# Retiming of the between-phase stage slots (`BETWEEN`) for one token group in the adaLN attention and MoE kernel

A Trainium2 kernel in raw Bass, reviewed for correctness before it was run.

## The reference

~~~python
import numpy as np
import jax
import jax.numpy as jnp
def _softmax(x, axis=-1):
    return jax.nn.softmax(x, axis=axis)
def _gelu(x):
    return jax.nn.gelu(x, approximate=True)
def _silu(x):
    return jax.nn.silu(x)
def _sigmoid(x):
    return jax.nn.sigmoid(x)
def _layernorm(x, axis=-1, eps=1e-05):
    m = jnp.mean(x, axis=axis, keepdims=True)
    v = jnp.var(x, axis=axis, keepdims=True)
    return (x - m) / jnp.sqrt(v + eps)
def _scatter_add(tgt, idx, src, axis=0):
    return tgt.at[idx].add(src)
def _segment_sum(src, seg, n):
    return jax.ops.segment_sum(src, seg, n)
kernel_name = 'mk_adaln_d1_jaxref_r8_efa4a6'
def setup_inputs(seed: int=0):
    np.random.seed(seed)
    _w = jnp.asarray
    def _L0_attn_setup():
        import jax, jax.numpy as jnp
        import numpy as np
        HEADS = 16
        DIM_HEAD = 128
        SCALE = 16.0
        EPS = 1e-05
        def _layernorm(x, g):
            mu = jnp.mean(x, axis=-1, keepdims=True)
            var = jnp.mean((x - mu) ** 2, axis=-1, keepdims=True)
            return (x - mu) * jax.lax.rsqrt(var + EPS) * g
        def _l2norm(t):
            return t * jax.lax.rsqrt(jnp.sum(t * t, axis=-1, keepdims=True) + 1e-12)
        key = jax.random.key(seed)
        ks = jax.random.split(key, 5)
        B, N, dim = (2, 256, 256)
        hidden = HEADS * DIM_HEAD
        x = jax.random.normal(ks[0], (B, N, dim), dtype=jnp.float32)
        g_norm = jnp.ones((dim,), dtype=jnp.float32)
        Wq = jax.random.normal(ks[1], (dim, hidden), dtype=jnp.float32) * dim ** (-0.5)
        Wkv = jax.random.normal(ks[2], (dim, 2 * DIM_HEAD), dtype=jnp.float32) * dim ** (-0.5)
        Wout = jax.random.normal(ks[3], (hidden, dim), dtype=jnp.float32) * hidden ** (-0.5)
        g_out = jnp.ones((dim,), dtype=jnp.float32)
        return {'x': x, 'g_norm': g_norm, 'Wq': Wq, 'Wkv': Wkv, 'Wout': Wout, 'g_out': g_out}
    _L0_attn_in = _L0_attn_setup()
    def _L0_ffn_setup():
        import jax, jax.numpy as jnp
        import numpy as np
        H = 256
        I = 176
        E = 8
        K = 2
        B, S = (4, 256)
        def _moe(x, router_w, w1, w2):
            b, s, h = x.shape
            xf = x.reshape(-1, h)
            T = xf.shape[0]
            logits = xf @ router_w.T
            topk_vals, topk_idx = jax.lax.top_k(logits, K)
            topk_w = jax.nn.softmax(topk_vals, axis=-1)
            exp_id = topk_idx.reshape(-1)
            exp_w = topk_w.reshape(-1)
            order = jnp.argsort(exp_id)
            x_sorted = xf[order // K]
            counts = jnp.bincount(exp_id, length=E).astype(jnp.int32)
            y1 = jax.lax.ragged_dot(x_sorted, jnp.swapaxes(w1, 1, 2), counts)
            gate, up = jnp.split(y1, 2, axis=-1)
            y_act = jax.nn.silu(gate) * up
            y2 = jax.lax.ragged_dot(y_act, jnp.swapaxes(w2, 1, 2), counts)
            inv = jnp.argsort(order)
            y_pairs = y2[inv] * exp_w[:, None]
            y = y_pairs.reshape(T, K, h).sum(axis=1)
            return y.reshape(b, s, h)
        key = jax.random.key(seed)
        k1, k2, k3, k4 = jax.random.split(key, 4)
        x = jax.random.normal(k1, (B, S, H), dtype=jnp.float32)
        router_w = jax.random.normal(k2, (E, H), dtype=jnp.float32) * 0.02
        w1 = jax.random.normal(k3, (E, 2 * I, H), dtype=jnp.float32) * 0.02
        w2 = jax.random.normal(k4, (E, H, I), dtype=jnp.float32) * 0.02
        return {'x': x, 'router_w': router_w, 'w1': w1, 'w2': w2}
    _L0_ffn_in = _L0_ffn_setup()
    _L0_c = _w((lambda *s: np.random.randn(*s).astype(np.float32) * 0.05)(2, 256))
    _L0_wmod = _w((lambda *s: np.random.randn(*s).astype(np.float32) * 0.05)(256, 6 * 256) * 256 ** (-0.5))
    _d = {'L0_attn_x': _L0_attn_in['x'], 'L0_attn_g_norm': _L0_attn_in['g_norm'], 'L0_attn_Wq': _L0_attn_in['Wq'], 'L0_attn_Wkv': _L0_attn_in['Wkv'], 'L0_attn_Wout': _L0_attn_in['Wout'], 'L0_attn_g_out': _L0_attn_in['g_out'], 'L0_ffn_router_w': _L0_ffn_in['router_w'], 'L0_ffn_w1': _L0_ffn_in['w1'], 'L0_ffn_w2': _L0_ffn_in['w2'], 'L0_c': _L0_c, 'L0_wmod': _L0_wmod}
    _x0 = _d['L0_attn_x']
    _d['L0_attn_x'] = jax.random.normal(jax.random.fold_in(jax.random.key(seed), 1), (2, 1024, 256), dtype=_x0.dtype)
    del _x0
    return _d
def reference(L0_attn_x, L0_attn_g_norm, L0_attn_Wq, L0_attn_Wkv, L0_attn_Wout, L0_attn_g_out, L0_ffn_router_w, L0_ffn_w1, L0_ffn_w2, L0_c, L0_wmod):
    def _L0_attn_ref(x, g_norm, Wq, Wkv, Wout, g_out):
        import jax, jax.numpy as jnp
        import numpy as np
        HEADS = 16
        DIM_HEAD = 128
        SCALE = 16.0
        EPS = 1e-05
        def _layernorm(x, g):
            mu = jnp.mean(x, axis=-1, keepdims=True)
            var = jnp.mean((x - mu) ** 2, axis=-1, keepdims=True)
            return (x - mu) * jax.lax.rsqrt(var + EPS) * g
        def _l2norm(t):
            return t * jax.lax.rsqrt(jnp.sum(t * t, axis=-1, keepdims=True) + 1e-12)
        B, N, dim = x.shape
        xn = _layernorm(x, g_norm)
        q = xn @ Wq
        kv = xn @ Wkv
        k, v = (kv[..., :DIM_HEAD], kv[..., DIM_HEAD:])
        q = q.reshape(B, N, HEADS, DIM_HEAD).transpose(0, 2, 1, 3)
        q = q * SCALE
        q = _l2norm(q)
        k = _l2norm(k)
        s = jnp.sqrt(SCALE).astype(x.dtype)
        q = q * s
        k = k * s
        sim = jnp.einsum('bhid,bjd->bhij', q, k)
        attn = jax.nn.softmax(sim.astype(jnp.float32), axis=-1).astype(sim.dtype)
        out = jnp.einsum('bhij,bjd->bhid', attn, v)
        out = out.transpose(0, 2, 1, 3).reshape(B, N, HEADS * DIM_HEAD)
        out = out @ Wout
        return _layernorm(out, g_out)
    def _L0_ffn_ref(x, router_w, w1, w2):
        import jax, jax.numpy as jnp
        import numpy as np
        H = 256
        I = 176
        E = 8
        K = 2
        B, S = (4, 256)
        def _moe(x, router_w, w1, w2):
            b, s, h = x.shape
            xf = x.reshape(-1, h)
            T = xf.shape[0]
            logits = xf @ router_w.T
            topk_vals, topk_idx = jax.lax.top_k(logits, K)
            topk_w = jax.nn.softmax(topk_vals, axis=-1)
            exp_id = topk_idx.reshape(-1)
            exp_w = topk_w.reshape(-1)
            order = jnp.argsort(exp_id)
            x_sorted = xf[order // K]
            counts = jnp.bincount(exp_id, length=E).astype(jnp.int32)
            y1 = jax.lax.ragged_dot(x_sorted, jnp.swapaxes(w1, 1, 2), counts)
            gate, up = jnp.split(y1, 2, axis=-1)
            y_act = jax.nn.silu(gate) * up
            y2 = jax.lax.ragged_dot(y_act, jnp.swapaxes(w2, 1, 2), counts)
            inv = jnp.argsort(order)
            y_pairs = y2[inv] * exp_w[:, None]
            y = y_pairs.reshape(T, K, h).sum(axis=1)
            return y.reshape(b, s, h)
        return _moe(x, router_w, w1, w2)
    x = L0_attn_x
    mod = (_silu(L0_c) @ L0_wmod).reshape(L0_c.shape[0], 6, 1, -1)
    sa, ca, ga, sb, cb, gb = (mod[:, 0], mod[:, 1], mod[:, 2], mod[:, 3], mod[:, 4], mod[:, 5])
    ga = (2 * (ga >= 0) - 1) * jnp.maximum(jnp.abs(ga), 0.25)
    gb = (2 * (gb >= 0) - 1) * jnp.maximum(jnp.abs(gb), 0.25)
    h = _layernorm(x, axis=-1) * (1 + ca) + sa
    x = x + ga * _L0_attn_ref(h, L0_attn_g_norm, L0_attn_Wq, L0_attn_Wkv, L0_attn_Wout, L0_attn_g_out)
    h = _layernorm(x, axis=-1) * (1 + cb) + sb
    x = x + gb * _L0_ffn_ref(h, L0_ffn_router_w, L0_ffn_w1, L0_ffn_w2)
    return x
_drawn_inputs = setup_inputs
def setup_inputs(seed=0):
    import zlib
    import numpy as np
    out = dict(_drawn_inputs(seed))
    spreads = {'L0_attn_g_norm': (1.0, 0.2), 'L0_attn_g_out': (1.0, 0.2)}
    factors = {'L0_ffn_router_w': 8.0, 'L0_ffn_w1': 8.0, 'L0_ffn_w2': 8.0}
    for name, (base, spread) in spreads.items():
        noise = np.random.default_rng([zlib.crc32(name.encode()), seed]).standard_normal(out[name].shape)
        drawn = base * np.exp(spread * noise) if base else spread * noise
        out[name] = jnp.asarray(drawn.astype(out[name].dtype))
    for name, factor in factors.items():
        out[name] = (out[name] * factor).astype(out[name].dtype)
    return out
~~~

## The kernel before

This version passed the check below.

Parts that the change does not touch are left out, as marked.

~~~python
from contextlib import ExitStack
import numpy as np
import concourse.bass as bass
from concourse import mybir
P = 128
BANK = 512
B, N, D = 2, 1024, 256
EPS_LN = 1e-5
EPS_Q = 1e-12 / 256.0
EPS_K = 1e-12
POOL_CONSTANTS = (-0.5, 1.5, EPS_LN, EPS_K, EPS_Q)
KC = D // P
HEADS, DH = 16, 128
PAIRS = HEADS // 2
NT = N // P
CH = N // BANK
STEPS = 2 * NT
ITERS = B * PAIRS
E, TOPK, INNER = 8, 2, 176
ROWS = E * INNER
RT = ROWS // P
GROUPS = B * N // BANK
GT = BANK // P
TILE = 2 * KC * P + D
SMALL = P + 1 + E
SHIFT, SCALE, GATE = 0, 1, 2
# ... lines 27 to 29 left out
ALU = mybir.AluOpType
ACT = mybir.ActivationFunctionType
AX = mybir.AxisListType
HI, LO = 0, 1
PASSES = ((LO, HI), (HI, HI), (HI, LO))
def shape_constants():
# ... lines 36 to 40 left out
    experts = np.tile(np.arange(E, dtype=np.float32), (P, 1))
    return np.concatenate([np.eye(P, dtype=np.float32), not_hi, experts, select], axis=1)
def adaln_block(nc, x, g_norm, wq, wkv, wout, g_out, router, experts_w, cond, wmod,
                consts, out):
    ctx = ExitStack()
    with ctx:
        def sb(name, shape, dt=F32, where=ctx):
            return where.enter_context(nc.sbuf_tensor(name, shape, dt))
        def sem(name):
            return ctx.enter_context(nc.semaphore(name))
# ... lines 51 to 59 left out
        LNS = 4 * GROUPS
# ... lines 61 to 138 left out
        pS = ctx.enter_context(nc.psum_tensor("pS", [P, 2, CH, BANK], F32))
        pO = ctx.enter_context(nc.psum_tensor("pO", [P, CH, BANK], F32))
        pX = ctx.enter_context(nc.psum_tensor("pX", [P, BANK], F32))
        pY = ctx.enter_context(nc.psum_tensor("pY", [P, BANK], F32))
        select_dram = nc.dram_tensor("select_dram", [2 * E, ROWS], F32, kind="Internal").ap()
# ... lines 144 to 909 left out
            def scores(b, s):
                h, j = (s // NT) % 2, s % NT
                for p, (a, m) in enumerate(PASSES):
                    for c in range(CH):
                        mm = pe.matmul(pS[:, s % 2, c, :], kT[b][:, a, j * P:(j + 1) * P], qT[:, h, m, c * BANK:(c + 1) * BANK],
                                       start=(p == 0), stop=(p == 2))
                mm.then_inc(scores_ready, 1)
            def weighted_values(it, b, s, fresh):
                j = s % NT
                pe.wait_ge(phi_ready, step(it, s) + 1)
                def part(p, a, m, c):
                    if m == LO:
                        pe.wait_ge(plo_ready, step(it, s) + 1)
                    moving = phi[:, s % 4, :] if m == HI else plo[:, s % 2, :]
                    return pe.matmul(pO[:, c, :], v[b][:, a, j, :], moving[:, c * BANK:(c + 1) * BANK],
                                     start=(j == 0 and p == 0), stop=(j == NT - 1 and p == 2))
                passes = list(enumerate(PASSES))
                if j:
                    for p, (a, m) in passes:
                        for c in range(CH):
                            mm = part(p, a, m, c)
                else:
                    for c in range(CH):
                        if not fresh:
                            pe.wait_ge(o_lo_ready, CH * (2 * it + s // NT - 1) + c + 1)
                        for p, (a, m) in passes:
                            mm = part(p, a, m, c)
                mm.then_inc(pv_done, 1)
            def sums(head, parity, c, free):
                pe.wait_ge(psum_added, 7 * (head + 1))
                if free:
                    pe.wait_ge(y_bank_free, y_job(head, c) - 1)
                for t in range(GT):
                    at = (GT * c + t) * P
                    mm = pe.transpose(pY[:, t * P:(t + 1) * P], psums[:, parity, at:at + P], ident)
                mm.then_inc(y_job_ready, 1)
            def project_out(head, k, parity, split):
                pe.wait_ge(y_bank_free, y_job(head, k + 1))
                if k == 0:
                    pe.wait_ge(o_lo_ready, CH * (head + 1))
                    pe.wait_ge(wout_lo_ready, split)
                for i in range(2):
                    t = 2 * k + i
                    for p, (a, m) in enumerate(PASSES):
                        mm = pe.matmul(pY[:, i * D:(i + 1) * D], oT[:, a, t * P:(t + 1) * P], wout_sb[:, parity, m, :], start=(p == 0), stop=(p == 2))
                mm.then_inc(y_job_ready, 1)
            pe.wait_ge(first_t_lo, 4)
            scores(0, 0)
            def between(slot):
                for g in range(GROUPS):
                    stage = stage_of(g, slot)
                    if stage in TRANSPOSES:
                        k = TRANSPOSES.index(stage)
                        pe.wait_ge(modulated, 2 * GROUPS + 4 * g + 4)
                        pe.wait_ge(x_out, 2 * (between_job(g, k) - 1))
                        for t in range(GT):
                            mm = pe.transpose(pX[:, t * P:(t + 1) * P], z[:, t, k * P:(k + 1) * P], ident)
                        mm.then_inc(x_job_ready, 1)
                    if stage == "logits":
                        pe.wait_ge(x_out, 2 * between_job(g, 1))
                        pe.wait_ge(router_lo, 1)
                        for p, (a, m) in enumerate(PASSES):
                            for c in range(KC):
                                mm = pe.matmul(pX[0:E, :], router_sb[:, a, c, :], xT[g // 2][:, m, c, (g % 2) * BANK:(g % 2 + 1) * BANK],
                                               start=(p == 0 and c == 0), stop=(p == 2 and c == KC - 1))
                        mm.then_inc(x_job_ready, 1)
                    if stage == "top_two":
                        pe.wait_ge(x_out, 2 * between_job(g, 2))
                        for t in range(GT):
                            mm = pe.transpose(pX[:, t * E:(t + 1) * E], logits_T[:, t * P:(t + 1) * P], ident[0:E, 0:E])
                        mm.then_inc(x_job_ready, 1)
                    if stage == "route_t":
                        pe.wait_ge(route_ready, g + 1)
                        pe.wait_ge(x_out, 2 * between_job(g, 3))
                        for t in range(GT):
                            mm = pe.transpose(pX[0:2 * E, t * P:(t + 1) * P], route[:, t, :], ident)
                        mm.then_inc(x_job_ready, 1)
            def up(n, parts=(0, 1)):
                g, t = n // RT, n % RT
                if n >= 2:
                    pe.wait_ge(u_done, n - 1)
                if g == 0:
                    pe.wait_ge(elo_ready, t + 1)
                if t == 0:
                    pe.wait_ge(x_out, 2 * between_job(g, 1))
                for u in parts:
                    for p, (a, m) in enumerate(PASSES):
                        for c in range(KC):
                            at = (KC * u + c) * P
                            mm = pe.matmul(pS[:, n % 2, u, :], experts_back[:, RT - 1 - t, a, at:at + P],
                                           xT[g // 2][:, m, c, (g % 2) * BANK:(g % 2 + 1) * BANK],
                                           start=(p == 0 and c == 0), stop=(p == 2 and c == KC - 1))
                if parts[-1] == 1:
                    mm.then_inc(gu_ready, 1)
            def routing(n):
                g, t = n // RT, n % RT
                if t == 0:
                    pe.wait_ge(x_out, 2 * between_job(g, 4))
                if n:
                    pe.wait_ge(a_done, n)
                else:
                    pe.wait_ge(select_in, 16)
                    pe.wait_ge(y_bank_free, y_job(2 * ITERS - 1, 5))
                pe.matmul(pY[:, :], select[:, t * P:(t + 1) * P], rT[:, g % 2, :], start=True, stop=True).then_inc(cw_ready, 1)
            def down(n):
                g, t = n // RT, n % RT
                pe.wait_ge(alo_done, n + 1)
                if t == 0 and g:
                    pe.wait_ge(o_mul, g)
                for i in range(GT):
                    for p, (a, m) in enumerate(PASSES):
                        w = (act_hi, act_lo)[a][:, n % 2, i * P:(i + 1) * P]
                        mm = pe.matmul(pO[:, i // 2, (i % 2) * D:(i % 2 + 1) * D], w, experts_back[:, RT - 1 - t, m, 2 * KC * P:TILE],
                                       start=(t == 0 and p == 0 and i % 2 == 0), stop=(t == RT - 1 and p == 2), skip_group_check=True)
                mm.then_inc(down_done, 1)
            def bank_x(it, b, jobs, name):
                k, job = int(name[-1]), x_job(it, b, jobs, name)
                q_batch = 1 if jobs is TURN else b
                if name[:-1] == "B":
                    transpose_head(1, k, job)
                if name[:-1] == "A":
                    pe.wait_ge(qn_ready, q_job(next_q(it, b, jobs), 2 * k + 1))
                    transpose_head(0, k, job)
                if name[:-1] == "KT":
                    pe.wait_ge(qn_ready, q_job(PAIRS - 1, 2 * k + 1))
                    transpose_head(0, k, job)
                if name[:-1] == "KV":
                    project(k, 1, wkv_sb, job)
                if name[:-1] == "Q":
                    if k == 0:
                        pe.wait_ge(wq_lo_ready, it + 2)
                    project(k, q_batch, wq_sb, job)
                if name[:-1] == "N":
                    pe.wait_ge(normed, GT * (ln_second(2 + it) + 1))
                    pe.wait_ge(x_out, 2 * (job - 1))
                    for t in range(GT):
                        mm = pe.transpose(pX[:, t * P:(t + 1) * P], z[:, t, k * P:(k + 1) * P], ident)
                    mm.then_inc(x_job_ready, 1)
            def steps(it, b, first, jobs):
                start, end = b == 0 and first, jobs is END
                for s in range(STEPS):
                    if not (end and s == STEPS - 1):
                        if not (start and s == 0):
                            pe.wait_ge(p32_ready, step(it, s))
                        if s == NT - 1:
                            pe.wait_ge(x_out, 2 * x_job(it, b, jobs, "B1"))
                        if s == STEPS - 1:
                            pe.wait_ge(x_out, 2 * x_job(it, b, jobs, "A1"))
                        scores(1 if jobs is TURN and s == STEPS - 1 else b, s + 1)
                    for name in jobs:
                        if jobs[name] == s:
                            bank_x(it, b, jobs, name)
                    if not start:
                        if s in ZB_AT:
                            sums(2 * it - 1, 1, ZB_AT.index(s), True)
                        if s in OB_AT:
                            project_out(2 * it - 1, OB_AT.index(s), 1, it)
                    if s in ZA_AT:
                        sums(2 * it, 0, ZA_AT.index(s), not start or s != ZA_AT[0])
                    if s in OA_AT:
                        project_out(2 * it, OA_AT.index(s), 0, it + 1)
                    if s:
                        weighted_values(it, b, s - 1, start and s == 1)
                    elif not start:
                        weighted_values(it - 1, b - 1 if first else b, STEPS - 1, False)
                    if first and b or end:
                        between(s if end else s - STEPS)
            iterations(pe, steps)
            weighted_values(ITERS - 1, B - 1, STEPS - 1, False)
            pe.wait_ge(p32_ready, STEPS * ITERS)
            for c in range(CH):
                up(0, (c,))
                sums(2 * ITERS - 1, 1, c, True)
            for k in range(4):
                project_out(2 * ITERS - 1, k, 1, ITERS)
                if k < 2:
                    up(1, (k,))
            routing(0)
            for n in range(GROUPS * RT):
                between(STEPS + n)
                if n + 2 < GROUPS * RT:
                    up(n + 2)
                if n + 1 < GROUPS * RT:
                    routing(n + 1)
                down(n)
LOOP = dict(B0=2, B1=3, Q0=4, Q1=6, Q2=7, Q3=10, A0=11, A1=13)
EARLY = dict(B0=2, B1=3, Q0=4, Q1=6, Q2=7, Q3=10, A0=11, A1=13, N0=14, N1=15)
TURN = dict(B0=1, B1=2, KV0=3, KV1=4, KV2=5, KV3=6, KT0=7, Q0=8, KT1=9, Q1=10, Q2=11, Q3=12, A0=13, A1=14)
END = dict(B0=2, B1=3)
Q_APPLY = dict(Q0=6, Q1=8, Q2=9, Q3=11)
APPLY = {len(LOOP): Q_APPLY, len(EARLY): Q_APPLY, len(END): {},
         len(TURN): dict(KV0=4, KV1=5, KV2=6, KV3=7, Q0=9, Q1=11, Q2=12, Q3=13)}
ENTRY = dict(stats_1=0, normalise_1=3, modulate_scale=4, stats_2=6, normalise_2=10)
WQ_SPLIT, WOUT_SPLIT = 2, 9
ZB_AT, OB_AT = [1, 2], [3, 4, 5, 7]
ZA_AT, OA_AT = [9, 11], [12, 13, 14, 15]
TRANSPOSES = ("transpose_0", "transpose_1")
STAGES = ("stats_1", "normalise_1", "gate_multiply", "stats_2", "normalise_2", "modulate_scale",
          *TRANSPOSES, "logits", "top_two", "weights", "route_t")
BETWEEN = ((-9, -6, -5, -3, -1, 1, 4, 5, 7, 9, 11, 13),
           (6, 11, 13, 16, 17, 18, 20, 21, 22, 23, 24, 25),
           (20, 22, 24, 26, 28, 29, 31, 32, 33, 34, 35, 36),
           (31, 33, 36, 37, 38, 39, 41, 42, 43, 44, 45, 46))
def stage_of(g, slot):
    return STAGES[BETWEEN[g].index(slot)] if slot in BETWEEN[g] else None
EXPERT_SPLIT = (12,)
AHEAD = 3
def head_pairs(wq):
    w = wq.reshape(KC, P, PAIRS, 2 * DH).transpose(2, 1, 0, 3).reshape(PAIRS, P, KC * 2 * DH)
    return np.concatenate([w, w[:1]])
def row_tiles(w1, w2):
    def stationary(w):
        return w.reshape(RT, P, KC, P).transpose(0, 3, 2, 1).reshape(RT, P, KC * P)
    down = w2.transpose(0, 2, 1).reshape(RT, P, D)
    return np.concatenate([stationary(w1[:, :INNER]), stationary(w1[:, INNER:]), down], axis=2)
def kernel(**inputs):
    import concourse.bacc as bacc
    from concourse.bass_utils import run_bass_kernel_spmd
    laid_out = {
        "x": np.asarray(inputs["L0_attn_x"]),
        "g_norm": np.asarray(inputs["L0_attn_g_norm"]).reshape(KC, P).T,
        "wq": head_pairs(np.asarray(inputs["L0_attn_Wq"])),
        "wkv": np.asarray(inputs["L0_attn_Wkv"]),
        "wout": np.asarray(inputs["L0_attn_Wout"]).reshape(PAIRS, 2, DH, D).transpose(0, 2, 1, 3).reshape(PAIRS, DH, 2 * D),
        "g_out": np.asarray(inputs["L0_attn_g_out"]),
        "router": np.asarray(inputs["L0_ffn_router_w"]).T,
        "experts_w": row_tiles(np.asarray(inputs["L0_ffn_w1"]), np.asarray(inputs["L0_ffn_w2"])),
        "cond": np.asarray(inputs["L0_c"]).T.reshape(KC, P, B).transpose(1, 0, 2),
        "wmod": np.asarray(inputs["L0_wmod"]),
        "consts": shape_constants(),
    }
    nc = bacc.Bacc("TRN2", target_bir_lowering=False, num_devices=1)
    arrays, args = {}, []
    for name, a in laid_out.items():
        a = np.ascontiguousarray(a)
        arrays[f"in_{name}"] = a
        args.append(nc.dram_tensor(f"in_{name}", a.shape, mybir.dt.from_np(a.dtype), kind="ExternalInput").ap())
    args.append(nc.dram_tensor("out_x", (B, N, D), F32, kind="ExternalOutput").ap())
    adaln_block(nc, *args)
    return run_bass_kernel_spmd(nc, [arrays], core_ids=[0]).results[0]["out_x"]
~~~

## The change

The work between attention and the expert layer (two layer norms, gate, modulation, transposes and routing) runs in numbered slots, so that it hides under attention steps and expert tiles. `BETWEEN` gives each of the four token groups one slot per entry of `STAGES`. The change moves group 1's gate multiply from slot 13 to 14 and its second statistics pass from 16 to 17. This gives the preceding work more time, and every later stage of the group keeps its slot.

~~~diff
--- before.py
+++ after.py
@@ -1106,9 +1106,9 @@
 TRANSPOSES = ("transpose_0", "transpose_1")
 STAGES = ("stats_1", "normalise_1", "gate_multiply", "stats_2", "normalise_2", "modulate_scale",
           *TRANSPOSES, "logits", "top_two", "weights", "route_t")
 BETWEEN = ((-9, -6, -5, -3, -1, 1, 4, 5, 7, 9, 11, 13),
-           (6, 11, 13, 16, 17, 18, 20, 21, 22, 23, 24, 25),
+           (6, 11, 14, 17, 17, 18, 20, 21, 22, 23, 24, 25),
            (20, 22, 24, 26, 28, 29, 31, 32, 33, 34, 35, 36),
            (31, 33, 36, 37, 38, 39, 41, 42, 43, 44, 45, 46))
 def stage_of(g, slot):
     return STAGES[BETWEEN[g].index(slot)] if slot in BETWEEN[g] else None
~~~

## The check

The check is the build for the chip, then a run in the instruction-level simulator with its race detector on. The run must end, and the outputs must be finite and agree with the reference within bounds. The ways it can end:

A. it passes
B. a data race: two accesses to the same memory (SBUF, PSUM or DRAM) that nothing orders, a PSUM bank conflict among them
C. a semaphore race: a wait that different increments can meet, or an increment or clear that is not ordered with a wait and can change what the wait sees
D. deadlock or hang: instructions wait on each other for ever, whether the build finds the cycle, the simulator stops, or the run times out
E. NaN or inf turns up in an output or on the way
F. wrong values: finite, but they differ from the reference by more than the check allows
G. a read of memory that was never written or still holds another tile's data, or an access out of bounds
H. the build refuses the kernel: no space, an operand or instruction that the hardware rules do not allow, or a check of the builder such as low-precision accumulation
I. the chip stops the program with an error

## The review, before the run

Only the row for group 1 changes, so the questions are which stage each engine emits in each slot, in what order, and whether the absolute semaphore counts still match.

**Slot lookup (least trusted place).** The new row is `(6, 11, 14, 17, 17, 18, 20, 21, 22, 23, 24, 25)`. Against `STAGES` it reads stats_1=6, normalise_1=11, gate_multiply=14, stats_2=17, normalise_2=17, modulate_scale=18, transpose_0=20 and so on. The dispatcher is `return STAGES[BETWEEN[g].index(slot)] if slot in BETWEEN[g] else None`. `tuple.index` returns the first match, so `stage_of(1, 17)` is `"stats_2"`. No slot value ever yields `"normalise_2"` for g = 1.

The two stages do not share slot 17: the second one disappears. Every engine that dispatches through `stage_of`, as `between` on the PE visibly does, omits group 1's second normalisation. The old row had 16 and 17, and the other three rows have no repeats.

**Counts on `normed`.** The PE's N jobs use `pe.wait_ge(normed, GT * (ln_second(2 + it) + 1))`, so one layer norm adds GT = 4. GROUPS = 2·1024/512 = 4 and `LNS = 4 * GROUPS` = 16. If the entry's eight norms come first, they give 32. Group 0's two between-phase norms give 40 and group 1's first gives 44. Group 1's modulation needs 48, and those last four increments are no longer emitted.

**Can later increments rescue the wait?** The next norm in order is group 2's normalise_1 at slot 22, whose stats_1 is at slot 20. `EPS_LN`, -0.5 and 1.5 sit in `POOL_CONSTANTS`, so the reciprocal deviation is probably computed on Pool. Two increments per entry group and four per between group on `modulated` suggest that whole-tile modulation runs there too.

An in-order engine stopped at slot 18 cannot reach the slot-20 work that slot 22 needs. If modulation sits on the engine that takes the statistics, the same argument holds. Only a different split of hidden work would let group 2 satisfy the wait. The result would then be stale `z` or a semaphore race.

**PE consequence.** At slot 20, tail n = 4 because the loop calls `between(STEPS + n)` with STEPS = 16. The PE executes `pe.wait_ge(modulated, 2 * GROUPS + 4 * g + 4)`, which is 8 + 4 + 4 = 16. If modulate_scale never starts, `modulated` stays below 16.

The PE then issues neither `up(6)`, `routing(5)` nor `down(4)`, so `gu_ready`, `cw_ready` and `down_done` stop. The expert engines stop behind it, and group 1's output is never stored. All earlier work still runs, including all of attention and group 0's first expert tiles.

**Order of the moved stages: safe.** gate_multiply at 14 still follows normalise_1 at 11 and precedes stats_2 at 17. Group 0's last slot before them is 13, and group 2 starts at 20. No stage changes order against another group on any counter.

**PSUM: safe.** The `pX` transposes, logits and routing keep their slots, and the `between_job` waits on `x_out` are unchanged. `pS`, `pO` and `pY` use is untouched. The PE emits nothing for the stages in slots 14 and 17.

**Build rules, space, shapes, dtypes: unchanged.** The table is plain Python data. A duplicate raises no error in the code shown, and all tensors and operands stay the same.

**Numerics.** If the modulation did not wait on `normed`, group 1 would modulate an old or unnormalised `z`, and 512 tokens would come out finite but wrong. Semaphores with absolute counts make a stop much more likely.

Chances: A 2%, B 2%, C 2%, D 87%, E 1%, F 4%, G 1%, H 1%, I 0%.

Forecast: D

## The result

The version deadlocked.

~~~text
DeadlockException: Deadlock detected!
simulate(): machine quiescent with 42 timeline(s) still parked — deadlock:
  core 0 I-1092: parked on SemWait { wait: SyncWait { sync_type: semaphore, id: 131, ant_name: Some("modulated"), wait_mode: sem_ge_imm, wait_value: Some(15), wait_reg: None }, receive_overhead_ns: 35 }
  core 0 I-1094: parked on DeviceAcquire { device: Engine { engine: Pool, component: WAIT_STAGE }, role: OTHER, parts: DeviceParts { mask: 65535, mode: 0 } }
  core 0 I-1096: parked on DeviceAcquire { device: Engine { engine: Pool, component: WAIT_STAGE }, role: OTHER, parts: DeviceParts { mask: 65535, mode: 0 } }
  core 0 I-1098: parked on DeviceAcquire { device: Engine { engine: Pool, component: WAIT_STAGE }, role: OTHER, parts: DeviceParts { mask: 65535, mode: 0 } }
  core 0 I-1100: parked on DeviceAcquire { device: Engine { engine: Pool, component: WAIT_STAGE }, role: OTHER, parts: DeviceParts { mask: 65535, mode: 0 } }
  core 0 I-1102: parked on DeviceAcquire { device: Engine { engine: Pool, component: WAIT_STAGE }, role: OTHER, parts: DeviceParts { mask: 65535, mode: 0 } }
  core 0 I-1104: parked on DeviceAcquire { device: Engine { engine: Pool, component: WAIT_STAGE }, role: OTHER, parts: DeviceParts { mask: 65535, mode: 0 } }
  core 0 I-1106: parked on DeviceAcquire { device: Engine { engine: Pool, component: WAIT_STAGE }, role: OTHER, parts: DeviceParts { mask: 65535, mode: 0 } }
  core 0 I-1108: parked on DeviceAcquire { device: Engine { engine: Pool, component: WAIT_STAGE }, role: OTHER, parts: DeviceParts { mask: 65535, mode: 0 } }
  core 0 I-144: parked on SemWait { wait: SyncWait { sync_type: semaphore, id: 185, ant_name: Some("elo_ready"), wait_mode: sem_ge_imm, wait_value: Some(6), wait_reg: None }, receive_overhead_ns: 0 }
  core 0 I-2714: parked on SemWait { wait: SyncWait { sync_type: semaphore, id: 178, ant_name: Some("a_done"), wait_mode: sem_ge_imm, wait_value: Some(4), wait_reg: None }, receive_overhead_ns: 4 }
  core 0 I-4619: parked on SemWait { wait: SyncWait { sync_type: semaphore, id: 130, ant_name: Some("normed"), wait_mode: sem_ge_imm, wait_value: Some(48), wait_reg: None }, receive_overhead_ns: 7 }
  core 0 I-4621: parked on DeviceAcquire { device: Engine { engine: DVE, component: WAIT_STAGE }, role: OTHER, parts: DeviceParts { mask: 65535, mode: 0 } }
  core 0 I-4623: parked on DeviceAcquire { device: Engine { engine: DVE, component: WAIT_STAGE }, role: OTHER, parts: DeviceParts { mask: 65535, mode: 0 } }
[cut]
~~~

## The repair

A later version passed the same check. Against the failing version:

~~~diff
--- before.py
+++ after.py
@@ -1101,24 +1101,24 @@
          len(TURN): dict(KV0=4, KV1=5, KV2=6, KV3=7, Q0=9, Q1=11, Q2=12, Q3=13)}
 ENTRY = dict(stats_1=0, normalise_1=3, modulate_scale=4, stats_2=6, normalise_2=10)
 WQ_SPLIT, WOUT_SPLIT = 2, 9
 ZB_AT, OB_AT = [1, 2], [3, 4, 5, 7]
 ZA_AT, OA_AT = [9, 11], [12, 13, 14, 15]
 TRANSPOSES = ("transpose_0", "transpose_1")
 STAGES = ("stats_1", "normalise_1", "gate_multiply", "stats_2", "normalise_2", "modulate_scale",
           *TRANSPOSES, "logits", "top_two", "weights", "route_t")
 BETWEEN = ((-9, -6, -5, -3, -1, 1, 4, 5, 7, 9, 11, 13),
-           (6, 11, 14, 17, 17, 18, 20, 21, 22, 23, 24, 25),
+           (6, 12, 14, 16, 17, 18, 20, 21, 22, 23, 24, 25),
            (20, 22, 24, 26, 28, 29, 31, 32, 33, 34, 35, 36),
            (31, 33, 36, 37, 38, 39, 41, 42, 43, 44, 45, 46))
 def stage_of(g, slot):
     return STAGES[BETWEEN[g].index(slot)] if slot in BETWEEN[g] else None
-EXPERT_SPLIT = (12,)
+EXPERT_SPLIT = (13,)
 AHEAD = 3
 def head_pairs(wq):
     w = wq.reshape(KC, P, PAIRS, 2 * DH).transpose(2, 1, 0, 3).reshape(PAIRS, P, KC * 2 * DH)
     return np.concatenate([w, w[:1]])
 def row_tiles(w1, w2):
     def stationary(w):
         return w.reshape(RT, P, KC, P).transpose(0, 3, 2, 1).reshape(RT, P, KC * P)
     down = w2.transpose(0, 2, 1).reshape(RT, P, D)
     return np.concatenate([stationary(w1[:, :INNER]), stationary(w1[:, INNER:]), down], axis=2)
~~~

## Which parts matter

Each of these was run through the same check:

- only the part of the repair at lines 1110 to 1110 (from `(6, 11, 14, 17, 17, 18, 20, 21, 22, 23, 24, 25),`) of the failing version: passed the check
- only the part of the repair at lines 1115 to 1115 (from `EXPERT_SPLIT = (12,)`) of the failing version: deadlocked, as before

## Why

**The fault.** The row for group 1 became `(6, 11, 14, 17, 17, 18, 20, 21, 22, 23, 24, 25)`. The lookup is `return STAGES[BETWEEN[g].index(slot)] if slot in BETWEEN[g] else None`, and `index` returns the first match. So `stage_of(1, 17)` gives "stats_2", and no slot gives "normalise_2" for group 1. The two stages do not share slot 17. The second is never emitted, and nothing in the build objects.

**The arithmetic.** `pe.wait_ge(normed, GT * (ln_second(2 + it) + 1))` counts GT = 4 per layer norm. Eight entry norms give 32, group 0's two between-phase norms give 40, and group 1's first gives 44. Group 1's second should give 48. The tool shows an instruction parked on "normed" with `wait_value: Some(48)`.

**Waiter and holder in code order.** Group 1's normalise_2 belonged in slot 17, and its modulate_scale is in slot 18. The next normalisation in the table is group 2's, in slot 22, on statistics from slot 20. The consumer at 18 therefore waits for increments whose producer is gone. The parked wait shows that the later producers, from slot 22 on, did not supply them either; by slot order they very probably stand behind it. I-4621 and I-4623 are parked on the DVE wait stage right after I-4619, so the waiter on 48 is very probably on the Vector engine.

**The rest of the machine.** "modulated" is 2·GROUPS = 8 after the entry and 12 after group 0, so 13 to 16 belong to group 1. I-1092 waits for 15, inside that range, and the eight instructions listed after it wait for Pool's wait stage, so it is very probably on Pool. "elo_ready" is below 6. In tail trip n = 3 the PE calls `up(5)`, which has g = 0 and t = 5 and executes `pe.wait_ge(elo_ready, t + 1)`, that is 6. So the PE got no further than that wait. The parked wait on "a_done" for 4 cannot then be `routing(4)`, which follows `up(5)` in the same trip. It belongs to an engine whose code is left out.

**The repair.** The row becomes `(6, 12, 14, 16, 17, 18, 20, 21, 22, 23, 24, 25)`, and this line alone passed the check. Moving stats_2 from 17 to 16 makes all twelve slots distinct, so "normalise_2" is dispatched at 17 again and the count can reach 48. That is a cure, because the missing work is emitted again.

`EXPERT_SPLIT = (13,)` alone deadlocked as before. It does not cure the fault and is not needed for the pass.

Moving normalise_1 from 11 to 12 was not separated from the 17 to 16 change. By the lookup it does not bear on the fault, since 11 was already unique. By the lookup, `(6, 11, 14, 16, 17, 18, 20, ...)` would restore the stage with a smaller edit; it was not run.

**Not settled.** The log does not print the current semaphore values, the engine of each parked wait, or why one wait is for 15 and not 13. The code that increments "normed", "modulated", "elo_ready" and "a_done" is left out, and the log is cut.

## On a chip

It would do harm on a chip too: the missing instructions are absent from the program itself, so the wait for 48 could not be met and the run should end in a timeout. This rests on the code and on the Trainium skill's "Debugging Trainium Hangs", which lists unsatisfiable semaphore waits among the causes of kernel hangs; no chip run is shown.

## The review in hindsight

The deciding step was evaluating the lookup on the new row: `tuple.index` returns the first match, so "the second one disappears". The count that followed gave 44 without the stage and 48 needed; the 48 is the value in the tool's message, and the 44 is not printed there.

One detail is doubtful and one was off. The review placed modulation probably on Pool; the log puts the wait on 48 just before instructions queued on DVE, so at least part of it very probably runs on the Vector engine. Whether Pool does a share is not shown. The review covered that case with a conditional sentence, so the forecast did not depend on it.

It also put the PE's stop too late. It wrote that at slot 20 the PE executes the wait for 16 on "modulated" and then issues neither `up(6)`, `routing(5)` nor `down(4)`. That assumed the PE would finish trip n = 3. The parked wait for `elo_ready` 6 shows that it could not pass `up(5)`, so `routing(4)` and `down(3)` were not issued either. The visible waits on `u_done`, `elo_ready` and `a_done` already tied the PE in that trip to other engines, which might be among those that stop at slot 18. A firm stopping point needed the producers of those semaphores, which are left out.

## What to carry to other kernels

When a schedule table is searched by value with `index`, check after every edit that each row has no repeated entry; a repeat drops a stage and does not merge two. A dropped stage takes its semaphore increments with it, so compare the last count emitted with the absolute value its consumers wait for. A check such as `len(set(row)) == len(row)` for every row would find this before a build (not run).
